# Start-up rework of the fused embedding, cross-interaction and MLP kernel: weight loads reordered across queues, first-chunk eviction shared between two engines, and the Vector engine's reductions rescheduled

A Trainium2 kernel in raw Bass, reviewed for correctness before it was run.

## The reference

~~~python
import numpy as np
import jax
import jax.numpy as jnp
def _softmax(x, axis=-1):
    return jax.nn.softmax(x, axis=axis)
def _gelu(x):
    return jax.nn.gelu(x, approximate=True)
def _silu(x):
    return jax.nn.silu(x)
def _sigmoid(x):
    return jax.nn.sigmoid(x)
def _layernorm(x, axis=-1, eps=1e-05):
    m = jnp.mean(x, axis=axis, keepdims=True)
    v = jnp.var(x, axis=axis, keepdims=True)
    return (x - m) / jnp.sqrt(v + eps)
def _scatter_add(tgt, idx, src, axis=0):
    return tgt.at[idx].add(src)
def _segment_sum(src, seg, n):
    return jax.ops.segment_sum(src, seg, n)
kernel_name = 'mk_dlrm_tower_d1_rec_r8_53687d'
def setup_inputs(seed: int=0):
    np.random.seed(seed)
    _w = jnp.asarray
    def _rec_inputs():
        import jax
        import jax.numpy as jnp
        _tk = jax.random.key(seed)
        dense_ctx = jax.random.normal(jax.random.fold_in(_tk, 190), (512, 16), jnp.float32)
        ids = jnp.stack([jax.random.randint(jax.random.fold_in(_tk, 200 + f), (512,), 0, v, jnp.int32) for f, v in enumerate([12500, 12500, 1000, 12500, 1000, 125000, 12500, 1250, 1250, 12500, 1250, 125000, 12500, 1000, 1250, 1250, 1250, 12500, 12500, 125000, 125000, 1000, 12500, 12500, 1000, 1000, 1250, 125000, 1250, 1000, 1250, 1250, 1250, 1250, 1000, 125000, 1000, 1000, 125000])], axis=1)
        tbl_0 = 0.05 * jax.random.normal(jax.random.fold_in(_tk, 500 + 0), (12500, 16), jnp.float32)
        tbl_1 = 0.05 * jax.random.normal(jax.random.fold_in(_tk, 500 + 1), (12500, 16), jnp.float32)
        tbl_2 = 0.05 * jax.random.normal(jax.random.fold_in(_tk, 500 + 2), (1000, 16), jnp.float32)
        tbl_3 = 0.05 * jax.random.normal(jax.random.fold_in(_tk, 500 + 3), (12500, 16), jnp.float32)
        tbl_4 = 0.05 * jax.random.normal(jax.random.fold_in(_tk, 500 + 4), (1000, 16), jnp.float32)
        tbl_5 = 0.05 * jax.random.normal(jax.random.fold_in(_tk, 500 + 5), (125000, 16), jnp.float32)
        tbl_6 = 0.05 * jax.random.normal(jax.random.fold_in(_tk, 500 + 6), (12500, 16), jnp.float32)
        tbl_7 = 0.05 * jax.random.normal(jax.random.fold_in(_tk, 500 + 7), (1250, 16), jnp.float32)
        tbl_8 = 0.05 * jax.random.normal(jax.random.fold_in(_tk, 500 + 8), (1250, 16), jnp.float32)
        tbl_9 = 0.05 * jax.random.normal(jax.random.fold_in(_tk, 500 + 9), (12500, 16), jnp.float32)
        tbl_10 = 0.05 * jax.random.normal(jax.random.fold_in(_tk, 500 + 10), (1250, 16), jnp.float32)
        tbl_11 = 0.05 * jax.random.normal(jax.random.fold_in(_tk, 500 + 11), (125000, 16), jnp.float32)
        tbl_12 = 0.05 * jax.random.normal(jax.random.fold_in(_tk, 500 + 12), (12500, 16), jnp.float32)
        tbl_13 = 0.05 * jax.random.normal(jax.random.fold_in(_tk, 500 + 13), (1000, 16), jnp.float32)
        tbl_14 = 0.05 * jax.random.normal(jax.random.fold_in(_tk, 500 + 14), (1250, 16), jnp.float32)
        tbl_15 = 0.05 * jax.random.normal(jax.random.fold_in(_tk, 500 + 15), (1250, 16), jnp.float32)
        tbl_16 = 0.05 * jax.random.normal(jax.random.fold_in(_tk, 500 + 16), (1250, 16), jnp.float32)
        tbl_17 = 0.05 * jax.random.normal(jax.random.fold_in(_tk, 500 + 17), (12500, 16), jnp.float32)
        tbl_18 = 0.05 * jax.random.normal(jax.random.fold_in(_tk, 500 + 18), (12500, 16), jnp.float32)
        tbl_19 = 0.05 * jax.random.normal(jax.random.fold_in(_tk, 500 + 19), (125000, 16), jnp.float32)
        tbl_20 = 0.05 * jax.random.normal(jax.random.fold_in(_tk, 500 + 20), (125000, 16), jnp.float32)
        tbl_21 = 0.05 * jax.random.normal(jax.random.fold_in(_tk, 500 + 21), (1000, 16), jnp.float32)
        tbl_22 = 0.05 * jax.random.normal(jax.random.fold_in(_tk, 500 + 22), (12500, 16), jnp.float32)
        tbl_23 = 0.05 * jax.random.normal(jax.random.fold_in(_tk, 500 + 23), (12500, 16), jnp.float32)
        tbl_24 = 0.05 * jax.random.normal(jax.random.fold_in(_tk, 500 + 24), (1000, 16), jnp.float32)
        tbl_25 = 0.05 * jax.random.normal(jax.random.fold_in(_tk, 500 + 25), (1000, 16), jnp.float32)
        tbl_26 = 0.05 * jax.random.normal(jax.random.fold_in(_tk, 500 + 26), (1250, 16), jnp.float32)
        tbl_27 = 0.05 * jax.random.normal(jax.random.fold_in(_tk, 500 + 27), (125000, 16), jnp.float32)
        tbl_28 = 0.05 * jax.random.normal(jax.random.fold_in(_tk, 500 + 28), (1250, 16), jnp.float32)
        tbl_29 = 0.05 * jax.random.normal(jax.random.fold_in(_tk, 500 + 29), (1000, 16), jnp.float32)
        tbl_30 = 0.05 * jax.random.normal(jax.random.fold_in(_tk, 500 + 30), (1250, 16), jnp.float32)
        tbl_31 = 0.05 * jax.random.normal(jax.random.fold_in(_tk, 500 + 31), (1250, 16), jnp.float32)
        tbl_32 = 0.05 * jax.random.normal(jax.random.fold_in(_tk, 500 + 32), (1250, 16), jnp.float32)
        tbl_33 = 0.05 * jax.random.normal(jax.random.fold_in(_tk, 500 + 33), (1250, 16), jnp.float32)
        tbl_34 = 0.05 * jax.random.normal(jax.random.fold_in(_tk, 500 + 34), (1000, 16), jnp.float32)
        tbl_35 = 0.05 * jax.random.normal(jax.random.fold_in(_tk, 500 + 35), (125000, 16), jnp.float32)
        tbl_36 = 0.05 * jax.random.normal(jax.random.fold_in(_tk, 500 + 36), (1000, 16), jnp.float32)
        tbl_37 = 0.05 * jax.random.normal(jax.random.fold_in(_tk, 500 + 37), (1000, 16), jnp.float32)
        tbl_38 = 0.05 * jax.random.normal(jax.random.fold_in(_tk, 500 + 38), (125000, 16), jnp.float32)
        _rk = jax.random.fold_in(_tk, 7)
        W_top1 = 0.0693375 * jax.random.normal(jax.random.fold_in(_tk, 801), (208, 512), jnp.float32)
        W_top2 = 0.0441942 * jax.random.normal(jax.random.fold_in(_tk, 802), (512, 256), jnp.float32)
        W_top3 = 0.0625 * jax.random.normal(jax.random.fold_in(_tk, 803), (256, 1), jnp.float32)
        b_top1 = jnp.zeros((512,), jnp.float32)
        b_top2 = jnp.zeros((256,), jnp.float32)
        return (dense_ctx, ids, tbl_0, tbl_1, tbl_2, tbl_3, tbl_4, tbl_5, tbl_6, tbl_7, tbl_8, tbl_9, tbl_10, tbl_11, tbl_12, tbl_13, tbl_14, tbl_15, tbl_16, tbl_17, tbl_18, tbl_19, tbl_20, tbl_21, tbl_22, tbl_23, tbl_24, tbl_25, tbl_26, tbl_27, tbl_28, tbl_29, tbl_30, tbl_31, tbl_32, tbl_33, tbl_34, tbl_35, tbl_36, tbl_37, tbl_38, W_top1, b_top1, W_top2, b_top2, W_top3)
    dense_ctx, ids, tbl_0, tbl_1, tbl_2, tbl_3, tbl_4, tbl_5, tbl_6, tbl_7, tbl_8, tbl_9, tbl_10, tbl_11, tbl_12, tbl_13, tbl_14, tbl_15, tbl_16, tbl_17, tbl_18, tbl_19, tbl_20, tbl_21, tbl_22, tbl_23, tbl_24, tbl_25, tbl_26, tbl_27, tbl_28, tbl_29, tbl_30, tbl_31, tbl_32, tbl_33, tbl_34, tbl_35, tbl_36, tbl_37, tbl_38, W_top1, b_top1, W_top2, b_top2, W_top3 = _rec_inputs()
    def _L0_rec_setup():
        import jax, jax.numpy as jnp
        import numpy as np
        key = jax.random.key(seed)
        k1, k2, k3 = jax.random.split(key, 3)
        B, F0, D = (1024, 39, 16)
        L = 128
        hash_x = jax.random.normal(k1, (B, F0, D), dtype=jnp.float32)
        W0 = jax.random.normal(k2, (F0 * F0, L), dtype=jnp.float32) * 0.05
        W1 = jax.random.normal(k3, (F0 * (L // 2), L), dtype=jnp.float32) * 0.05
        return {'hash_x': hash_x, 'W0': W0, 'W1': W1}
    _L0_rec_all = _L0_rec_setup()
    _L0_rec_in = {k: v for k, v in _L0_rec_all.items() if k in ('W0', 'W1')}
    del _L0_rec_all
    return {'dense_ctx': dense_ctx, 'ids': ids, 'tbl_0': tbl_0, 'tbl_1': tbl_1, 'tbl_2': tbl_2, 'tbl_3': tbl_3, 'tbl_4': tbl_4, 'tbl_5': tbl_5, 'tbl_6': tbl_6, 'tbl_7': tbl_7, 'tbl_8': tbl_8, 'tbl_9': tbl_9, 'tbl_10': tbl_10, 'tbl_11': tbl_11, 'tbl_12': tbl_12, 'tbl_13': tbl_13, 'tbl_14': tbl_14, 'tbl_15': tbl_15, 'tbl_16': tbl_16, 'tbl_17': tbl_17, 'tbl_18': tbl_18, 'tbl_19': tbl_19, 'tbl_20': tbl_20, 'tbl_21': tbl_21, 'tbl_22': tbl_22, 'tbl_23': tbl_23, 'tbl_24': tbl_24, 'tbl_25': tbl_25, 'tbl_26': tbl_26, 'tbl_27': tbl_27, 'tbl_28': tbl_28, 'tbl_29': tbl_29, 'tbl_30': tbl_30, 'tbl_31': tbl_31, 'tbl_32': tbl_32, 'tbl_33': tbl_33, 'tbl_34': tbl_34, 'tbl_35': tbl_35, 'tbl_36': tbl_36, 'tbl_37': tbl_37, 'tbl_38': tbl_38, 'W_top1': W_top1, 'b_top1': b_top1, 'W_top2': W_top2, 'b_top2': b_top2, 'W_top3': W_top3, 'L0_rec_W0': _L0_rec_in['W0'], 'L0_rec_W1': _L0_rec_in['W1']}
def reference(dense_ctx, ids, tbl_0, tbl_1, tbl_2, tbl_3, tbl_4, tbl_5, tbl_6, tbl_7, tbl_8, tbl_9, tbl_10, tbl_11, tbl_12, tbl_13, tbl_14, tbl_15, tbl_16, tbl_17, tbl_18, tbl_19, tbl_20, tbl_21, tbl_22, tbl_23, tbl_24, tbl_25, tbl_26, tbl_27, tbl_28, tbl_29, tbl_30, tbl_31, tbl_32, tbl_33, tbl_34, tbl_35, tbl_36, tbl_37, tbl_38, W_top1, b_top1, W_top2, b_top2, W_top3, L0_rec_W0, L0_rec_W1):
    import jax
    import jax.numpy as jnp
    def _L0_rec_ref(hash_x, W0, W1):
        import jax, jax.numpy as jnp
        import numpy as np
        x0 = hash_x
        B, F0, D = x0.shape
        L = W0.shape[1]
        z0 = jnp.einsum('bid,bjd->bdij', x0, x0).reshape(B, D, F0 * F0)
        cur0 = jax.nn.relu(jnp.einsum('bdk,kl->bld', z0, W0))
        next_h, direct0 = jnp.split(cur0, 2, axis=1)
        Fk = next_h.shape[1]
        z1 = jnp.einsum('bid,bjd->bdij', x0, next_h).reshape(B, D, F0 * Fk)
        cur1 = jax.nn.relu(jnp.einsum('bdk,kl->bld', z1, W1))
        result = jnp.concatenate([direct0, cur1], axis=1)
        return jnp.sum(result, axis=-1)
    e = jnp.stack([tbl_0[ids[:, 0]], tbl_1[ids[:, 1]], tbl_2[ids[:, 2]], tbl_3[ids[:, 3]], tbl_4[ids[:, 4]], tbl_5[ids[:, 5]], tbl_6[ids[:, 6]], tbl_7[ids[:, 7]], tbl_8[ids[:, 8]], tbl_9[ids[:, 9]], tbl_10[ids[:, 10]], tbl_11[ids[:, 11]], tbl_12[ids[:, 12]], tbl_13[ids[:, 13]], tbl_14[ids[:, 14]], tbl_15[ids[:, 15]], tbl_16[ids[:, 16]], tbl_17[ids[:, 17]], tbl_18[ids[:, 18]], tbl_19[ids[:, 19]], tbl_20[ids[:, 20]], tbl_21[ids[:, 21]], tbl_22[ids[:, 22]], tbl_23[ids[:, 23]], tbl_24[ids[:, 24]], tbl_25[ids[:, 25]], tbl_26[ids[:, 26]], tbl_27[ids[:, 27]], tbl_28[ids[:, 28]], tbl_29[ids[:, 29]], tbl_30[ids[:, 30]], tbl_31[ids[:, 31]], tbl_32[ids[:, 32]], tbl_33[ids[:, 33]], tbl_34[ids[:, 34]], tbl_35[ids[:, 35]], tbl_36[ids[:, 36]], tbl_37[ids[:, 37]], tbl_38[ids[:, 38]]], axis=1)
    z = _L0_rec_ref(e, L0_rec_W0, L0_rec_W1)
    z = z.reshape(z.shape[0], -1)
    h = jnp.concatenate([z, dense_ctx], axis=1)
    h = jnp.maximum(h @ W_top1 + b_top1, 0.0)
    h = jnp.maximum(h @ W_top2 + b_top2, 0.0)
    y = h @ W_top3
    return y
_drawn_inputs = setup_inputs
def setup_inputs(seed=0):
    import zlib
    import numpy as np
    out = dict(_drawn_inputs(seed))
    spreads = {'b_top1': (0.0, 0.8), 'b_top2': (0.0, 0.457)}
    factors = {'tbl_0': 8.0,
     'tbl_1': 8.0,
     'tbl_2': 8.0,
     'tbl_3': 8.0,
     'tbl_4': 8.0,
     'tbl_5': 8.0,
     'tbl_6': 8.0,
     'tbl_7': 8.0,
     'tbl_8': 8.0,
     'tbl_9': 8.0,
     'tbl_10': 8.0,
     'tbl_11': 8.0,
     'tbl_12': 8.0,
     'tbl_13': 8.0,
     'tbl_14': 8.0,
     'tbl_15': 8.0,
     'tbl_16': 8.0,
     'tbl_17': 8.0,
     'tbl_18': 8.0,
     'tbl_19': 8.0,
     'tbl_20': 8.0,
     'tbl_21': 8.0,
     'tbl_22': 8.0,
     'tbl_23': 8.0,
     'tbl_24': 8.0,
     'tbl_25': 8.0,
     'tbl_26': 8.0,
     'tbl_27': 8.0,
     'tbl_28': 8.0,
     'tbl_29': 8.0,
     'tbl_30': 8.0,
     'tbl_31': 8.0,
     'tbl_32': 8.0,
     'tbl_33': 8.0,
     'tbl_34': 8.0,
     'tbl_35': 8.0,
     'tbl_36': 8.0,
     'tbl_37': 8.0,
     'tbl_38': 8.0,
     'L0_rec_W1': 8.0}
    for name, (base, spread) in spreads.items():
        noise = np.random.default_rng([zlib.crc32(name.encode()), seed]).standard_normal(out[name].shape)
        drawn = base * np.exp(spread * noise) if base else spread * noise
        out[name] = jnp.asarray(drawn.astype(out[name].dtype))
    for name, factor in factors.items():
        out[name] = (out[name] * factor).astype(out[name].dtype)
    return out
~~~

## The kernel before

This version passed the check below.

~~~python
from contextlib import ExitStack
import numpy as np
import concourse.bass as bass
from concourse import mybir
ALU = mybir.AluOpType
ACT = mybir.ActivationFunctionType
AX = mybir.AxisListType
F32 = mybir.dt.float32
F32R = mybir.dt.float32r
I32 = mybir.dt.int32
U32 = mybir.dt.uint32
P = 128
B = 512
F = 39
D = 16
HALF = 64
CB = 32
N = CB * D
CHUNKS = B // CB
DENSE = 16
M1, M2 = 512, 256
STEP = 8
FR = F + 1
QUADS = 4
SLOTS = FR * CB // P
GW = SLOTS * D
T0 = 7
DUOS = [[0, 1], [2, 3], [4, 5], [6]]
ND = len(DUOS)
G = 5
T1 = G * QUADS
SPREAD = [0]
WIDE = [1, 2, 3, 4]
SPREAD_FROM = [0, 14, 16, 37]
WIDE_FROM = [[2, 6], [30, 33], [10, 18], [22, 26]]
WHOLE = 2
VT = (G - 1) * QUADS
VG = G - 1
RING = 3
RING0 = 2
BUFS = 3
def is_v(n):
    return n % G != WHOLE
def v_count(n):
    return n // G * VG + n % G + (n % G < WHOLE)
def slot1(g):
    return QUADS * (VG if g == WHOLE else g - (g > WHOLE))
def rows_of(f):
    return [2 * QUADS * (f - STEP * q) + 2 * q for q in range(QUADS) if 0 <= f - STEP * q < 2 * STEP]
def pairs():
    order = [(f, f) for f in range(F)] + [(i, j) for i in range(F) for j in range(i + 1, F)]
    return [order[P * t:P * t + P] for t in range(T0)]
def build(nc, ids, table, select, w0a, w0b, mix, w1, wt1, bt1, wt2, bt2, wt3, dense, out):
    with ExitStack() as ctx:
        def sb(name, shape, dt=F32):
            return ctx.enter_context(nc.sbuf_tensor(name, shape, dt))
        def ps(name, shape):
            return ctx.enter_context(nc.psum_tensor(name, shape, F32))
        def sem(name):
            return ctx.enter_context(nc.semaphore(name))
        ids_sb = sb("ids_sb", [P, 1 + CHUNKS, SLOTS], I32)
        rows_sb = sb("rows_sb", [P, CHUNKS, SLOTS], U32)
        found = sb("found", [P, BUFS, 3, GW])
        x_rows = nc.dram_tensor("x_rows", (BUFS, 3, FR, N), F32, kind="Internal")
        x_wide = sb("x_wide", [P, len(WIDE), QUADS * N])
        x_parts = sb("x_parts", [P, BUFS, N], F32R)
        select_sb = sb("select_sb", [P, T0 + len(SPREAD), P], F32R)
        w0 = sb("w0", [P, T0, P])
        mix_sb = sb("mix_sb", [P, T0, F])
        w1_sb = sb("w1_sb", [P, T1, P])
        w1_hi = sb("w1_hi", [P, VT, P], F32R)
        w1_lo = sb("w1_lo", [P, VT, P], F32R)
        squares = sb("squares", [P, RING0, 2, N])
        z = sb("z", [P, RING, QUADS, N])
        z_hi = sb("z_hi", [P, RING, QUADS, N], F32R)
        z_lo = sb("z_lo", [P, RING, QUADS, N], F32R)
        staging = z[:, :, :, :].rearrange("p r a n -> p (r a n)")
        select_in = staging[:, 0:(T0 + len(SPREAD)) * P]
        w0b_sb = staging[:, (T0 + len(SPREAD)) * P:(2 * T0 + len(SPREAD)) * P]
        h = sb("h", [P, 2, N])
        direct = sb("direct", [HALF, N])
        cur1 = sb("cur1", [P, N])
        feat_a = sb("feat_a", [P, B])
        feat_b = sb("feat_b", [HALF + DENSE, B])
        wt1a_sb = sb("wt1a_sb", [P, M1])
        wt1b_sb = sb("wt1b_sb", [HALF + DENSE, M1])
        wt2_sb = sb("wt2_sb", [P, M1 // P, M2])
        wt3_sb = sb("wt3_sb", [P, M2 // P])
        bt1_sb = sb("bt1_sb", [P, M1 // P])
        bt2_sb = sb("bt2_sb", [P, M2 // P])
        y_sb = sb("y_sb", [1, B])
        spread = ps("spread", [P, QUADS, N])
        sums = ps("sums", [P, 2, N])
        acc0 = ps("acc0", [P, N])
        acc1 = ps("acc1", [P, N])
        hid1_sb = sb("hid1_sb", [P, M1 // P, B])
        hid1 = [hid1_sb[:, m, :] for m in range(M1 // P)]
        hid2 = [z[:, 2, m, :] for m in range(M2 // P)]
        hid1_acc = [sums[:, 0, :], sums[:, 1, :], acc0[:, :], spread[:, 0, :]]
        hid2_acc = [spread[:, 1 + m, :] for m in range(M2 // P)]
        y_acc = spread[0:1, 3, :]
        early, late = slice(0, B - 2 * CB), slice(B - 2 * CB, B)
        ids_in = sem("ids_in")
        select_in_done = sem("select_in_done")
        w0_in = sem("w0_in")
        mix_in = sem("mix_in")
        w1_in = sem("w1_in")
        mlp_in = sem("mlp_in")
        rows_ready = sem("rows_ready")
        select_ready = sem("select_ready")
        w0_ready = sem("w0_ready")
        mixed = sem("mixed")
        w1_hi_ready = sem("w1_hi_ready")
        w1_lo_ready = sem("w1_lo_ready")
        gathered = [sem(f"gathered_{b}") for b in range(BUFS)]
        found_hi_done = sem("found_hi_done")
        found_lo_done = sem("found_lo_done")
        rows_out = [sem(f"rows_out_{b}") for b in range(BUFS)]
        placed = [sem(f"placed_{b}") for b in range(BUFS)]
        wide_in = [sem(f"wide_in_{i}") for i in range(len(WIDE))]
        summed = sem("summed")
        squared = sem("squared")
        contracted0 = sem("contracted0")
        h_ready = sem("h_ready")
        evicted0 = sem("evicted0")
        reduced0 = sem("reduced0")
        spread_done = sem("spread_done")
        multiplied = sem("multiplied")
        half_multiplied = sem("half_multiplied")
        hi_done = sem("hi_done")
        half_hi_done = sem("half_hi_done")
        lo_done = sem("lo_done")
        contracted1_hi = sem("contracted1_hi")
        contracted1 = sem("contracted1")
        evicted1 = sem("evicted1")
        reduced1 = sem("reduced1")
        hid1_done = sem("hid1_done")
        hid1_relu = sem("hid1_relu")
        hid2_done = sem("hid2_done")
        hid2_relu = sem("hid2_relu")
        y_done = sem("y_done")
        y_ready = sem("y_ready")
        out_done = sem("out_done")
        def uses(c):
            return c // BUFS + 1
        def place(queue, c, half):
            b = c % BUFS
            queue.wait_ge(rows_out[b], 16 * uses(c))
            start = x_rows[b, half, 0, 0:1]
            queue.dma_start(x_parts[half:P:2, b, :].bitcast(F32),
                            bass.AP(start.tensor, start.offset, [[N, 2 * STEP], [STEP * N, QUADS], [1, N]])
                            ).then_inc(placed[b], 16)
        block = ctx.enter_context(nc.Block())
        @block.sync
        def _(sp):
            def lay_out(c):
                b = c % BUFS
                sp.wait_ge(found_lo_done, c + 1)
                start = x_rows[b, 0, 0, 0:1]
                sp.dma_start(bass.AP(start.tensor, start.offset, [[GW, P], [FR * N, 3], [1, GW]]),
                             found[:, b, :, :]).then_inc(rows_out[b], 16)
            def widen(c, i):
                if c:
                    sp.wait_ge(multiplied, G * (c - 1) + WIDE[i] + 1)
                def spread_row(parts, t, f, count):
                    sp.dma_start(x_wide[parts, i, t * N:(t + count) * N],
                                 x_rows[c % BUFS, 2, f:f + count, :].rearrange("f n -> (f n)").unsqueeze(0)
                                 .to_broadcast([parts.stop - parts.start, count * N])).then_inc(wide_in[i], 16)
                middle, outer = WIDE_FROM[i]
                spread_row(slice(32, 96), 0, middle, QUADS)
                if WIDE[i] == WHOLE:
                    spread_row(slice(0, 32), 0, middle, 1)
                    spread_row(slice(0, 32), 1, outer + 1, QUADS - 1)
                else:
                    spread_row(slice(0, 32), 0, outer, QUADS)
                spread_row(slice(96, P), 0, outer, QUADS)
            def bring(c):
                if c >= BUFS:
                    sp.wait_ge(placed[c % BUFS], 32 * uses(c - BUFS))
                    sp.wait_ge(multiplied, G * (c - BUFS + 1))
                lay_out(c)
                if c >= BUFS:
                    sp.wait_ge(spread_done, len(SPREAD) * (c - BUFS + 1))
                    sp.wait_ge(summed, ND * (c - BUFS + 1))
                place(sp, c, 0)
                if c:
                    place(sp, c, 1)
            sp.dma_start(ids_sb[:, :, :], ids).then_inc(ids_in, 16)
            sp.dma_start(w1_sb[:, :, :], w1).then_inc(w1_in, 16)
            for dst, src in ((wt1a_sb[:, :], wt1[HALF:HALF + P, :]),
                             (wt1b_sb[0:HALF, :], wt1[0:HALF, :]),
                             (wt1b_sb[HALF:, :], wt1[HALF + P:, :]),
                             (wt2_sb[:, :, :], wt2), (wt3_sb[:, :], wt3), (bt1_sb[:, :], bt1),
                             (bt2_sb[:, :], bt2), (feat_b[HALF:, :], dense)):
                sp.dma_start(dst, src).then_inc(mlp_in, 16)
            bring(0)
            widen(0, 0)
            widen(0, 1)
            bring(1)
            widen(0, 2)
            widen(0, 3)
            widen(1, 0)
            widen(1, 1)
            bring(2)
            widen(1, 2)
            widen(1, 3)
            for c in range(1, CHUNKS - 1):
                if c + 2 < CHUNKS:
                    bring(c + 2)
                for i in range(len(WIDE)):
                    widen(c + 1, i)
            sp.wait_ge(y_ready, 1)
            sp.dma_start(out, y_sb[:, :]).then_inc(out_done, 16)
            sp.wait_ge(out_done, 16)
        @block.gpsimd
        def _(pool):
            for c in range(CHUNKS):
                b = c % BUFS
                if c < 2:
                    pool.wait_ge(rows_ready, c + 1)
                if c >= BUFS:
                    pool.wait_ge(rows_out[b], 16 * uses(c - BUFS))
                for s in range(SLOTS):
                    pool.indirect_dma_start(
                        out=found[:, b, 2, s * D:s * D + D], out_offset=None, in_=table,
                        in_offset=bass.IndirectOffsetOnAxis(ap=rows_sb[:, c, s:s + 1], axis=0)
                    ).then_inc(gathered[b], 16)
        @block.scalar
        def _(act):
            def split(c):
                b = c % BUFS
                act.wait_ge(gathered[b], 16 * SLOTS * uses(c))
                nc.scalar.activation(found[:, b, 0, :].bitcast(F32R), found[:, b, 2, :],
                                     ACT.Copy).then_inc(found_hi_done, 1)
            def square(q):
                n = len(DUOS[q % ND])
                rows = slice(0, P) if n == 2 else slice(HALF, P)
                act.wait_ge(summed, q + 1)
                if q >= RING0:
                    act.wait_ge(contracted0, q - RING0 + 1)
                nc.scalar.activation(squares[rows, q % RING0, 0:n, :], sums[rows, 0:n, :], ACT.Square).then_inc(squared, 1)
            def evict0(c):
                par = c % 2
                act.wait_ge(contracted0, ND * (c + 1))
                if c >= 2:
                    act.wait_ge(multiplied, G * (c - 1))
                nc.scalar.activation(h[0:HALF, par, :], acc0[0:HALF, :], ACT.Relu, scale=0.5).then_inc(h_ready, 1)
                nc.scalar.activation(h[HALF:P, par, :], acc0[0:HALF, :], ACT.Relu, scale=0.5).then_inc(h_ready, 1)
                if c:
                    act.wait_ge(reduced0, c)
                nc.scalar.activation(direct[:, :], acc0[HALF:P, :], ACT.Relu, scale=0.5).then_inc(evicted0, 1)
            def evict1(c):
                act.wait_ge(contracted1, G * (c + 1))
                if c:
                    act.wait_ge(reduced1, c)
                nc.scalar.activation(cur1[:, :], acc1[:, :], ACT.Relu).then_inc(evicted1, 1)
            def high_part(n):
                act.wait_ge(multiplied, n + 1)
                if n >= RING and is_v(n - RING):
                    act.wait_ge(lo_done, v_count(n - RING))
                    act.wait_ge(contracted1_hi, v_count(n - RING))
                nc.scalar.activation(z_hi[:, n % RING], z[:, n % RING], ACT.Copy).then_inc(hi_done, 1)
            def hid1_act(m, batch):
                if m == 0 and batch == early:
                    act.wait_ge(mlp_in, 16 * 8)
                act.wait_ge(hid1_done, m + 1 + (M1 // P if batch == late else 0))
                nc.scalar.activation(hid1[m][:, batch], hid1_acc[m][:, batch], ACT.Relu,
                                     bias=bt1_sb[:, m:m + 1]).then_inc(hid1_relu, 1)
            def hid2_act(m, batch):
                if m == 0 and batch == early:
                    act.wait_ge(contracted1, G * CHUNKS - 2)
                act.wait_ge(hid2_done, m + 1 + (M2 // P if batch == late else 0))
                nc.scalar.activation(hid2[m][:, batch], hid2_acc[m][:, batch], ACT.Relu,
                                     bias=bt2_sb[:, m:m + 1]).then_inc(hid2_relu, 1)
            act.wait_ge(ids_in, 16)
            act.dma_start(select_in, select).then_inc(select_in_done, 16)
            act.dma_start(w0[:, :, :], w0a).then_inc(w0_in, 16)
            act.dma_start(w0b_sb, w0b).then_inc(w0_in, 16)
            act.dma_start(mix_sb[:, :, :], mix).then_inc(mix_in, 16)
            act.wait_ge(select_in_done, 16)
            nc.scalar.activation(select_sb[:, :, :].rearrange("p t m -> p (t m)"), select_in,
                                 ACT.Copy).then_inc(select_ready, 1)
            act.wait_ge(w1_in, 16)
            nc.scalar.activation(w1_hi[:, :, :], w1_sb[:, 0:VT, :], ACT.Copy).then_inc(w1_hi_ready, 1)
            split(0)
            place(act, 0, 1)
            for d in range(ND):
                square(d)
            split(1)
            evict0(0)
            act.wait_ge(half_multiplied, 1)
            nc.scalar.activation(z_hi[:, 0, 0:2], z[:, 0, 0:2], ACT.Copy).then_inc(half_hi_done, 1)
            act.wait_ge(multiplied, 1)
            nc.scalar.activation(z_hi[:, 0, 2:], z[:, 0, 2:], ACT.Copy).then_inc(hi_done, 1)
            for c in range(CHUNKS):
                for g in range(G):
                    n = G * c + g
                    if g == 0 and c < 2:
                        square(ND * (c + 1))
                    if g == 0 and c:
                        evict1(c - 1)
                    if n == 0:
                        high_part(1)
                    if g == 0 and c < 2:
                        square(ND * (c + 1) + 1)
                    if g < 2 and c + 1 < CHUNKS:
                        square(ND * (c + 1) + 2 + g)
                    if g > 2 and 0 < c < CHUNKS - 2:
                        square(ND * (c + 2) + g - 3)
                    if 0 < n < G * CHUNKS - 1 and is_v(n + 1):
                        high_part(n + 1)
                    if g == 2 and c + 1 < CHUNKS:
                        evict0(c + 1)
                    if g == 1 and c + 2 < CHUNKS:
                        split(c + 2)
                    if c == CHUNKS - 1 and g < M1 // P:
                        hid1_act(g, early)
            for m in range(M2 // P):
                hid2_act(m, early)
            evict1(CHUNKS - 1)
            for m in range(M1 // P):
                hid1_act(m, late)
            for m in range(M2 // P):
                hid2_act(m, late)
            act.wait_ge(y_done, 2)
            nc.scalar.activation(y_sb[:, :], y_acc, ACT.Copy).then_inc(y_ready, 1)
        @block.vector
        def _(dve):
            def split(c):
                b = c % BUFS
                dve.wait_ge(found_hi_done, c + 1)
                nc.vector.tensor_tensor(found[:, b, 1, :].bitcast(F32R), found[:, b, 2, :], found[:, b, 0, :],
                                        ALU.subtract).then_inc(found_lo_done, 1)
            def multiply(n):
                c, g = n // G, n % G
                if g == 0:
                    dve.wait_ge(h_ready, 2 * (c + 1))
                if g in SPREAD:
                    dve.wait_ge(spread_done, len(SPREAD) * c + SPREAD.index(g) + 1)
                    x = spread[:, :, :]
                else:
                    dve.wait_ge(wide_in[WIDE.index(g)], 16 * (4 if g == WHOLE else 3) * (c + 1))
                    x = x_wide[:, WIDE.index(g), :].rearrange("p (t n) -> p t n", n=N)
                if n >= RING and is_v(n - RING):
                    dve.wait_ge(lo_done, v_count(n - RING))
                elif n >= RING:
                    dve.wait_ge(contracted1, n - RING + 1)
                nc.vector.tensor_tensor(z[:, n % RING], x,
                                        h[:, c % 2, :].unsqueeze(1).to_broadcast([P, QUADS, N]),
                                        ALU.mult).then_inc(multiplied, 1)
            def low_part(n):
                dve.wait_ge(hi_done, v_count(n))
                if n >= RING and is_v(n - RING):
                    dve.wait_ge(contracted1, n - RING + 1)
                nc.vector.tensor_tensor(z_lo[:, n % RING], z[:, n % RING], z_hi[:, n % RING],
                                        ALU.subtract).then_inc(lo_done, 1)
            def reduce0(c):
                dve.wait_ge(evicted0, c + 1)
                nc.vector.tensor_reduce(feat_b[0:HALF, c * CB:c * CB + CB],
                                        direct[:, :].rearrange("p (b d) -> p b d", d=D), AX.X,
                                        ALU.add).then_inc(reduced0, 1)
            def reduce1(c):
                dve.wait_ge(evicted1, c + 1)
                nc.vector.tensor_reduce(feat_a[:, c * CB:c * CB + CB],
                                        cur1[:, :].rearrange("p (b d) -> p b d", d=D), AX.X,
                                        ALU.add).then_inc(reduced1, 1)
            dve.wait_ge(ids_in, 16)
            nc.vector.tensor_tensor(rows_sb[:, 0, :], ids_sb[:, 1, :], ids_sb[:, 0, :], ALU.add).then_inc(rows_ready, 1)
            nc.vector.tensor_tensor(rows_sb[:, 1:, :], ids_sb[:, 2:, :],
                                    ids_sb[:, 0:1, :].to_broadcast([P, CHUNKS - 1, SLOTS]),
                                    ALU.add).then_inc(rows_ready, 1)
            dve.wait_ge(w0_in, 32)
            nc.vector.tensor_tensor(w0[:, :, :], w0[:, :, :], w0b_sb.rearrange("p (t m) -> p t m", m=P),
                                    ALU.add).then_inc(w0_ready, 1)
            dve.wait_ge(mixed, 1)
            nc.vector.tensor_copy(w0[0:F, 0, :], acc1[0:F, 0:P]).then_inc(w0_ready, 1)
            split(0)
            dve.wait_ge(w1_hi_ready, 1)
            nc.vector.tensor_tensor(w1_lo[:, :, :], w1_sb[:, 0:VT, :], w1_hi[:, :, :],
                                    ALU.subtract).then_inc(w1_lo_ready, 1)
            dve.wait_ge(select_ready, 1)
            split(1)
            dve.wait_ge(h_ready, 2)
            dve.wait_ge(spread_done, 1)
            nc.vector.tensor_tensor(z[:, 0, 0:2], spread[:, 0:2, :],
                                    h[:, 0, :].unsqueeze(1).to_broadcast([P, 2, N]), ALU.mult).then_inc(half_multiplied, 1)
            nc.vector.tensor_tensor(z[:, 0, 2:], spread[:, 2:, :],
                                    h[:, 0, :].unsqueeze(1).to_broadcast([P, 2, N]), ALU.mult).then_inc(multiplied, 1)
            for c in range(CHUNKS):
                for g in range(G):
                    n = G * c + g
                    if n + 1 < G * CHUNKS:
                        multiply(n + 1)
                    if n == 2:
                        split(2)
                    if is_v(n):
                        low_part(n)
                    if n == 0:
                        reduce0(0)
                    if g == 1 and 0 < c < CHUNKS - 2:
                        split(c + 2)
                    if g == 1 and c:
                        reduce1(c - 1)
                    if g == G - 1 and c + 1 < CHUNKS:
                        reduce0(c + 1)
            reduce1(CHUNKS - 1)
        @block.tensor
        def _(pe):
            def add_up(q):
                c = q // ND
                if q % ND == 0:
                    pe.wait_ge(placed[c % BUFS], 32 * uses(c))
                if q:
                    pe.wait_ge(squared, q)
                for a, t in enumerate(DUOS[q % ND]):
                    last = nc.tensor.matmul(sums[:, a, :], select_sb[:, t, :], x_parts[:, c % BUFS, :],
                                            start=True, stop=True)
                last.then_inc(summed, 1)
            def keep_busy(acc, count):
                for _ in range(count):
                    nc.tensor.matmul(acc[:, :], select_sb[:, 0, :],
                                     select_sb[:, 0:N // P, :].rearrange("p t m -> p (t m)"), start=True, stop=True)
            def contract0(q):
                c, d = q // ND, q % ND
                if d == 0 and c:
                    pe.wait_ge(evicted0, c)
                pe.wait_ge(squared, q + 1)
                rows = slice(0, P) if d < ND - 1 else slice(HALF, P)
                for a, t in enumerate(DUOS[d]):
                    last = nc.tensor.matmul(acc0[:, :], w0[rows, t, :], squares[rows, q % RING0, a, :],
                                            start=(t == 0), stop=(t == T0 - 1))
                last.then_inc(contracted0, 1)
            def spread_out(n):
                c, i = n // G, SPREAD.index(n % G)
                if i:
                    pe.wait_ge(multiplied, G * c + SPREAD[i - 1] + 1)
                elif c:
                    pe.wait_ge(multiplied, G * (c - 1) + SPREAD[-1] + 1)
                for q in range(QUADS):
                    rows = slice(32 * q, 32 * q + 32)
                    last = nc.tensor.matmul(spread[:, q, :], select_sb[rows, T0 + i, :], x_parts[rows, c % BUFS, :],
                                            start=True, stop=True)
                last.then_inc(spread_done, 1)
            def contract1_hi(n):
                c, g, r = n // G, n % G, n % RING
                if g == 0 and c:
                    pe.wait_ge(evicted1, c)
                pe.wait_ge(*((hi_done, v_count(n)) if n else (half_hi_done, 1)))
                for a in range(QUADS):
                    t = slot1(g) + a
                    if n == 0 and a == 2:
                        pe.wait_ge(hi_done, 1)
                    nc.tensor.matmul(acc1[:, :], w1_hi[:, t, :], z_hi[:, r, a, :], start=(t == 0), stop=False)
                    last = nc.tensor.matmul(acc1[:, :], w1_lo[:, t, :], z_hi[:, r, a, :], start=False, stop=False)
                last.then_inc(contracted1_hi, 1)
            def contract1_lo(n):
                g, r = n % G, n % RING
                pe.wait_ge(lo_done, v_count(n))
                for a in range(QUADS):
                    last = nc.tensor.matmul(acc1[:, :], w1_hi[:, slot1(g) + a, :], z_lo[:, r, a, :],
                                            start=False, stop=(g == G - 1 and a == QUADS - 1))
                last.then_inc(contracted1, 1)
            def contract1_whole(n, beside):
                r = n % RING
                pe.wait_ge(multiplied, n + 1)
                nc.tensor.matmul(acc1[:, :], w1_sb[0:HALF, VT, :], z[0:HALF, r, 0, :], start=False, stop=False)
                if beside is not None:
                    contract0(beside)
                for a in range(1, QUADS):
                    last = nc.tensor.matmul(acc1[:, :], w1_sb[:, VT + a, :], z[:, r, a, :],
                                            start=False, stop=False)
                last.then_inc(contracted1, 1)
            def hid1_of(m, batch):
                cols = slice(m * P, m * P + P)
                if m == 0 and batch == early:
                    pe.wait_ge(mlp_in, 16 * 8)
                    pe.wait_ge(reduced0, CHUNKS - 2)
                    pe.wait_ge(reduced1, CHUNKS - 2)
                    pe.wait_ge(squared, ND * CHUNKS)
                if m == 2 and batch == early:
                    pe.wait_ge(evicted0, CHUNKS)
                if m == 3 and batch == early:
                    pe.wait_ge(multiplied, G * (CHUNKS - 1) + SPREAD[-1] + 1)
                if batch == late:
                    pe.wait_ge(hid1_relu, m + 1)
                nc.tensor.matmul(hid1_acc[m][:, batch], wt1b_sb[:, cols], feat_b[:, batch],
                                 start=True, stop=False)
                nc.tensor.matmul(hid1_acc[m][:, batch], wt1a_sb[:, cols], feat_a[:, batch],
                                 start=False, stop=True).then_inc(hid1_done, 1)
            def hid2_of(m, batch):
                if batch == late:
                    pe.wait_ge(hid2_relu, m + 1)
                for k in range(M1 // P):
                    if m == 0:
                        pe.wait_ge(hid1_relu, k + 1 + (M1 // P if batch == late else 0))
                    last = nc.tensor.matmul(hid2_acc[m][:, batch], wt2_sb[:, k, m * P:m * P + P], hid1[k][:, batch],
                                            start=(k == 0), stop=(k == M1 // P - 1))
                last.then_inc(hid2_done, 1)
            def y_of(batch):
                for k in range(M2 // P):
                    pe.wait_ge(hid2_relu, k + 1 + (M2 // P if batch == late else 0))
                    last = nc.tensor.matmul(y_acc[:, batch], wt3_sb[:, k:k + 1], hid2[k][:, batch],
                                            start=(k == 0), stop=(k == M2 // P - 1))
                last.then_inc(y_done, 1)
            pe.wait_ge(w0_ready, 1)
            pe.wait_ge(mix_in, 16)
            for t in range(T0):
                last = nc.tensor.matmul(acc1[0:F, 0:P], mix_sb[:, t, :], w0[:, t, :],
                                        start=(t == 0), stop=(t == T0 - 1))
            last.then_inc(mixed, 1)
            pe.wait_ge(select_ready, 1)
            keep_busy(acc0, 36)
            add_up(0)
            spread_out(0)
            pe.wait_ge(w0_ready, 2)
            for d in range(ND):
                if d + 1 < ND:
                    add_up(d + 1)
                contract0(d)
            keep_busy(acc1, 14)
            pe.wait_ge(w1_in, 16)
            pe.wait_ge(w1_lo_ready, 1)
            add_up(ND)
            contract1_hi(0)
            add_up(ND + 1)
            contract0(ND)
            contract1_lo(0)
            contract1_hi(1)
            add_up(ND + 2)
            contract0(ND + 1)
            contract1_lo(1)
            add_up(ND + 3)
            contract0(ND + 2)
            contract1_whole(2, ND + 3)
            spread_out(G)
            contract1_hi(3)
            contract1_lo(3)
            contract1_hi(4)
            for c in range(1, CHUNKS):
                for g in range(G):
                    n = G * c + g
                    if n == G:
                        add_up(2 * ND)
                    if g == 0:
                        contract1_lo(n - 1)
                    if n == G:
                        add_up(2 * ND + 1)
                        contract0(2 * ND)
                    if (n + 2) % G in SPREAD and n + 2 < G * CHUNKS:
                        spread_out(n + 2)
                    if g < 2 and c + 1 < CHUNKS:
                        add_up(ND * (c + 1) + 2 + g)
                        contract0(ND * (c + 1) + 1 + g)
                    if g > 2 and c + 2 < CHUNKS:
                        add_up(ND * (c + 2) + g - 3)
                    if g == G - 1 and c + 2 < CHUNKS:
                        contract0(ND * (c + 2))
                    if n >= G * (CHUNKS - 1) - 1:
                        m = n - G * (CHUNKS - 1) + 1
                        if m < M1 // P:
                            hid1_of(m, early)
                        else:
                            hid2_of(m - M1 // P, early)
                    if g and is_v(n - 1):
                        contract1_lo(n - 1)
                    if n and is_v(n):
                        contract1_hi(n)
                    elif n:
                        contract1_whole(n, ND * (c + 1) + ND - 1 if c + 1 < CHUNKS else None)
            contract1_lo(G * CHUNKS - 1)
            y_of(early)
            pe.wait_ge(reduced0, CHUNKS)
            pe.wait_ge(reduced1, CHUNKS)
            for m in range(M1 // P):
                hid1_of(m, late)
            for m in range(M2 // P):
                hid2_of(m, late)
            y_of(late)
def layout(inputs):
    ids = np.ascontiguousarray(inputs["ids"]).astype(np.int32)
    tables = [np.ascontiguousarray(inputs[f"tbl_{f}"]) for f in range(F)]
    fields = list(range(F)) + [F - 1]
    starts = np.cumsum([0] + [t.shape[0] for t in tables])[fields].astype(np.int32)
    by_slot = np.zeros((P, 1 + CHUNKS, SLOTS), np.int32)
    by_slot[:, 0] = np.repeat(starts, CB).reshape(P, SLOTS)
    for c in range(CHUNKS):
        by_slot[:, 1 + c] = ids[c * CB:c * CB + CB, fields].T.reshape(P, SLOTS)
    from_w0 = np.asarray(inputs["L0_rec_W0"]).reshape(F, F, P)
    w0a, w0b = np.zeros((2, T0 * P, P), np.float32)
    select = np.zeros((P, T0 + len(SPREAD), P), np.float32)
    mix = np.zeros((T0 * P, F), np.float32)
    for t, tile_pairs in enumerate(pairs()):
        for r, (i, j) in enumerate(tile_pairs, HALF if t == T0 - 1 else 0):
            w0a[t * P + r] = from_w0[i, j]
            if i != j:
                w0b[t * P + r] = from_w0[j, i]
            for f in (i, j):
                row = rows_of(f)[0]
                select[row:row + 2, t, r] = 1.0
                mix[t * P + r, f] = -1.0 if i != j else 2.0
    w1 = np.zeros((P, T1, P), np.float32)
    from_w1 = np.asarray(inputs["L0_rec_W1"]).reshape(F, HALF, P)
    for i, g in enumerate(SPREAD):
        for q in range(QUADS):
            for a in range(2):
                f = SPREAD_FROM[q] + 2 * i + a
                row = [r for r in rows_of(f) if r // 32 == q][0]
                select[row:row + 2, T0 + i, HALF * a:HALF * a + HALF] = 1.0
                w1[HALF * a:HALF * a + HALF, slot1(g) + q] = from_w1[f]
    for i, g in enumerate(WIDE):
        middle, outer = WIDE_FROM[i]
        for k in range(QUADS):
            first = g == WHOLE and k == 0
            for p in range(HALF if first else P):
                f = (middle if first or 32 <= p < 96 else outer) + k
                w1[p, slot1(g) + k] = from_w1[f, p % HALF]
    def by_tile(a):
        return np.ascontiguousarray(a.reshape(T0, P, -1).transpose(1, 0, 2))
    return {
        "ids": by_slot,
        "table": np.concatenate(tables),
        "select": select.reshape(P, (T0 + len(SPREAD)) * P),
        "w0a": by_tile(w0a),
        "w0b": by_tile(w0b).reshape(P, T0 * P),
        "mix": by_tile(mix),
        "w1": w1,
        "wt1": np.asarray(inputs["W_top1"]),
        "bt1": np.ascontiguousarray(np.asarray(inputs["b_top1"]).reshape(M1 // P, P).T),
        "wt2": np.ascontiguousarray(np.asarray(inputs["W_top2"]).reshape(M1 // P, P, M2).transpose(1, 0, 2)),
        "bt2": np.ascontiguousarray(np.asarray(inputs["b_top2"]).reshape(M2 // P, P).T),
        "wt3": np.ascontiguousarray(np.asarray(inputs["W_top3"]).reshape(M2 // P, P).T),
        "dense": np.ascontiguousarray(np.asarray(inputs["dense_ctx"]).T),
    }
def kernel(**inputs):
    import concourse.bacc as bacc
    from concourse.bass_utils import run_bass_kernel_spmd
    nc = bacc.Bacc("TRN2", target_bir_lowering=False, num_devices=1)
    arrays, args = {}, []
    for name, a in layout(inputs).items():
        arrays[f"in_{name}_dram"] = a
        args.append(nc.dram_tensor(f"in_{name}_dram", a.shape, mybir.dt.from_np(a.dtype), kind="ExternalInput").ap())
    args.append(nc.dram_tensor("out_0_dram", (1, B), F32, kind="ExternalOutput").ap())
    build(nc, *args)
    got = run_bass_kernel_spmd(nc, [arrays], core_ids=[0]).results[0]["out_0_dram"]
    return got.reshape(B, 1)
~~~

## The change

The change shortens the start-up and removes stalls from the Vector engine's steady loop. The first-layer weights `w0a` and `w0b` are loaded from the sync queue ahead of `w1`, and the MLP weights, needed only at the end, are loaded after the first chunks have been laid out. For chunk 0 the two copies of `h` are produced side by side, the lower half by the Scalar engine and the upper half by the Vector engine. The reductions into `feat_a` and `feat_b` move to places in the loop where their inputs should already be ready.

~~~diff
--- before.py
+++ after.py
@@ -185,15 +185,11 @@
                 place(sp, c, 0)
                 if c:
                     place(sp, c, 1)
             sp.dma_start(ids_sb[:, :, :], ids).then_inc(ids_in, 16)
+            sp.dma_start(w0[:, :, :], w0a).then_inc(w0_in, 16)
+            sp.dma_start(w0b_sb, w0b).then_inc(w0_in, 16)
             sp.dma_start(w1_sb[:, :, :], w1).then_inc(w1_in, 16)
-            for dst, src in ((wt1a_sb[:, :], wt1[HALF:HALF + P, :]),
-                             (wt1b_sb[0:HALF, :], wt1[0:HALF, :]),
-                             (wt1b_sb[HALF:, :], wt1[HALF + P:, :]),
-                             (wt2_sb[:, :, :], wt2), (wt3_sb[:, :], wt3), (bt1_sb[:, :], bt1),
-                             (bt2_sb[:, :], bt2), (feat_b[HALF:, :], dense)):
-                sp.dma_start(dst, src).then_inc(mlp_in, 16)
             bring(0)
             widen(0, 0)
             widen(0, 1)
             bring(1)
@@ -203,8 +199,14 @@
             widen(1, 1)
             bring(2)
             widen(1, 2)
             widen(1, 3)
+            for dst, src in ((wt1a_sb[:, :], wt1[HALF:HALF + P, :]),
+                             (wt1b_sb[0:HALF, :], wt1[0:HALF, :]),
+                             (wt1b_sb[HALF:, :], wt1[HALF + P:, :]),
+                             (wt2_sb[:, :, :], wt2), (wt3_sb[:, :], wt3), (bt1_sb[:, :], bt1),
+                             (bt2_sb[:, :], bt2), (feat_b[HALF:, :], dense)):
+                sp.dma_start(dst, src).then_inc(mlp_in, 16)
             for c in range(1, CHUNKS - 1):
                 if c + 2 < CHUNKS:
                     bring(c + 2)
                 for i in range(len(WIDE)):
@@ -244,9 +246,10 @@
                 act.wait_ge(contracted0, ND * (c + 1))
                 if c >= 2:
                     act.wait_ge(multiplied, G * (c - 1))
                 nc.scalar.activation(h[0:HALF, par, :], acc0[0:HALF, :], ACT.Relu, scale=0.5).then_inc(h_ready, 1)
-                nc.scalar.activation(h[HALF:P, par, :], acc0[0:HALF, :], ACT.Relu, scale=0.5).then_inc(h_ready, 1)
+                if c:
+                    nc.scalar.activation(h[HALF:P, par, :], acc0[0:HALF, :], ACT.Relu, scale=0.5).then_inc(h_ready, 1)
                 if c:
                     act.wait_ge(reduced0, c)
                 nc.scalar.activation(direct[:, :], acc0[HALF:P, :], ACT.Relu, scale=0.5).then_inc(evicted0, 1)
             def evict1(c):
@@ -273,10 +276,8 @@
                 nc.scalar.activation(hid2[m][:, batch], hid2_acc[m][:, batch], ACT.Relu,
                                      bias=bt2_sb[:, m:m + 1]).then_inc(hid2_relu, 1)
             act.wait_ge(ids_in, 16)
             act.dma_start(select_in, select).then_inc(select_in_done, 16)
-            act.dma_start(w0[:, :, :], w0a).then_inc(w0_in, 16)
-            act.dma_start(w0b_sb, w0b).then_inc(w0_in, 16)
             act.dma_start(mix_sb[:, :, :], mix).then_inc(mix_in, 16)
             act.wait_ge(select_in_done, 16)
             nc.scalar.activation(select_sb[:, :, :].rearrange("p t m -> p (t m)"), select_in,
                                  ACT.Copy).then_inc(select_ready, 1)
@@ -379,8 +380,10 @@
             nc.vector.tensor_tensor(w1_lo[:, :, :], w1_sb[:, 0:VT, :], w1_hi[:, :, :],
                                     ALU.subtract).then_inc(w1_lo_ready, 1)
             dve.wait_ge(select_ready, 1)
             split(1)
+            dve.wait_ge(contracted0, ND)
+            nc.vector.tensor_scalar(h[HALF:P, 0, :], acc0[0:HALF, :], 0.5, 0.0, ALU.mult, ALU.max).then_inc(h_ready, 1)
             dve.wait_ge(h_ready, 2)
             dve.wait_ge(spread_done, 1)
             nc.vector.tensor_tensor(z[:, 0, 0:2], spread[:, 0:2, :],
                                     h[:, 0, :].unsqueeze(1).to_broadcast([P, 2, N]), ALU.mult).then_inc(half_multiplied, 1)
@@ -388,22 +391,24 @@
                                     h[:, 0, :].unsqueeze(1).to_broadcast([P, 2, N]), ALU.mult).then_inc(multiplied, 1)
             for c in range(CHUNKS):
                 for g in range(G):
                     n = G * c + g
+                    if g == G - 1 and 0 < c < CHUNKS - 1:
+                        reduce0(c + 1)
+                        reduce1(c - 1)
                     if n + 1 < G * CHUNKS:
                         multiply(n + 1)
-                    if n == 2:
-                        split(2)
                     if is_v(n):
                         low_part(n)
-                    if n == 0:
+                    if n == 2:
                         reduce0(0)
+                        split(2)
+                    if n == G + 1:
+                        reduce0(1)
                     if g == 1 and 0 < c < CHUNKS - 2:
                         split(c + 2)
-                    if g == 1 and c:
+                    if g == 1 and c == CHUNKS - 1:
                         reduce1(c - 1)
-                    if g == G - 1 and c + 1 < CHUNKS:
-                        reduce0(c + 1)
             reduce1(CHUNKS - 1)
         @block.tensor
         def _(pe):
             def add_up(q):
@@ -501,16 +506,17 @@
                     pe.wait_ge(hid2_relu, k + 1 + (M2 // P if batch == late else 0))
                     last = nc.tensor.matmul(y_acc[:, batch], wt3_sb[:, k:k + 1], hid2[k][:, batch],
                                             start=(k == 0), stop=(k == M2 // P - 1))
                 last.then_inc(y_done, 1)
+            pe.wait_ge(select_ready, 1)
             pe.wait_ge(w0_ready, 1)
             pe.wait_ge(mix_in, 16)
             for t in range(T0):
                 last = nc.tensor.matmul(acc1[0:F, 0:P], mix_sb[:, t, :], w0[:, t, :],
                                         start=(t == 0), stop=(t == T0 - 1))
             last.then_inc(mixed, 1)
-            pe.wait_ge(select_ready, 1)
-            keep_busy(acc0, 36)
+            pe.wait_ge(found_hi_done, 1)
+            keep_busy(acc0, 21)
             add_up(0)
             spread_out(0)
             pe.wait_ge(w0_ready, 2)
             for d in range(ND):
~~~

## The check

The check is the build for the chip, then a run in the instruction-level simulator with its race detector on. The run must end, and the outputs must be finite and agree with the reference within bounds. The ways it can end:

A. it passes
B. a data race: two accesses to the same memory (SBUF, PSUM or DRAM) that nothing orders, a PSUM bank conflict among them
C. a semaphore race: a wait that different increments can meet, or an increment or clear that is not ordered with a wait and can change what the wait sees
D. deadlock or hang: instructions wait on each other for ever, whether the build finds the cycle, the simulator stops, or the run times out
E. NaN or inf turns up in an output or on the way
F. wrong values: finite, but they differ from the reference by more than the check allows
G. a read of memory that was never written or still holds another tile's data, or an access out of bounds
H. the build refuses the kernel: no space, an operand or instruction that the hardware rules do not allow, or a check of the builder such as low-precision accumulation
I. the chip stops the program with an error

## The review, before the run

**Shared eviction of `acc0` in chunk 0 (least trust).** ACT reads `acc0[0:HALF, :]` after `act.wait_ge(contracted0, ND * (c + 1))`. DVE reads the same partitions after `dve.wait_ge(contracted0, ND)`. Nothing orders the two reads, so they probably overlap in one bank and in quadrants 0 and 1.

As data this is harmless, because both only read. The Trainium skill's page "PSUM — Partial Sum Buffer" says that a ScalarE read against a VectorE read on one bank and quadrant also collides on silicon. If the detector treats every same-bank pair as a conflict, this line fails. If it needs at least one write, the line passes. The earlier version has no unordered ACT/DVE pair on a bank, so it does not settle the question.

**Write after that DVE read.** `evicted0` covers only ACT's reads. The next writer of `acc0` is `contract0(ND)`. PE issues `contract1_hi(0)` before it, which waits for `half_hi_done`. That follows `half_multiplied`, which follows the DVE `tensor_scalar` in DVE order and through `h_ready`. This is ordered.

**`h_ready`.** Chunk 0 gets one increment from ACT and one from DVE. Later chunks get two from ACT, so `2 * (c + 1)` still holds. ACT's increments for chunk 1 come after its wait on `half_multiplied`, which follows DVE's wait for 2. Only the two intended increments can meet that wait.

**`h` reuse.** `evict0(2)` overwrites parity 0 after `multiplied >= 5`, so after all chunk-0 products. Safe.

**`reduce0` count.** Chunk 0 runs at n=2, chunk 1 at n=6, and chunks 2 to 15 at g=4 of c=1 to 14. That is sixteen, in order. `evict0(1)` needs `reduced0 >= 1`. ACT reaches it after `high_part(3)`, which needs `multiply(3)`, and DVE issues that just before `reduce0(0)`. `evict0(2)` needs `reduce0(1)` at n=6, which needs only `evict0(1)`. No cycle.

**`reduce1` count.** Chunks 0 to 13 run at g=4 of c=1 to 14, 14 at c=15 g=1, and 15 after the loop. That is sixteen, in order. `evict1(c)` at (c+1, 0) waits for `reduced1 >= c`, met by `reduce1(c-1)` at (c, 4), or at (15, 1) for c=15.

**g=4 stall.** `reduce0(c + 1)` now precedes `multiply(5c + 5)`. It needs `evict0(c+1)`, which ACT issues at g=2 after `contract1_whole(5c+2, ...)`. That waits for `multiply(5c+2)`, and the `contract0` inside it for `squared`; neither needs `multiply(5c + 5)`. No cycle.

**Early MLP.** At n=74 PE waits for `reduced1 >= 14`, which is `reduce1(13)` at DVE (14, 4). DVE needs `evict1(13)`, `evict0(15)` and `low_part(73)` first. All of these depend on PE work before n=74.

**Moved loads.** `w0_in` still totals 32, and `w0b_sb` in `z[:, 0, 2:]` is consumed by DVE before it overwrites that slot. `select_in` lies in `z[:, 0, 0:2]` and is covered by `select_ready`. `mlp_in` still totals 128, and both PE and ACT wait for it before any use. SP reaches those loads after `multiplied >= 5`.

**PE start.** `mixed` is signalled before the new `found_hi_done` wait. `split(0)` on ACT does not need PE, so no cycle. `keep_busy` only writes `acc0`, and `contract0(0)` restarts it with `start=True`.

**Values and legality.** Multiplying by 0.5 and then taking max with 0.0 equals Relu with scale 0.5. The instruction has one PSUM input, 64 partitions starting at 0 and at 64, and immediate scalars. It is fp32 throughout, and no read precedes its write.

Everything except the read pair is closed by a semaphore. Two reads carry no data hazard, so passing is the likelier outcome.

A 0.60, B 0.30, C 0.03, D 0.03, E 0.005, F 0.01, G 0.005, H 0.015, I 0.005
Forecast: A

## The result

The version failed with a data race.

~~~text
PsumBankConflict: PSUM bank conflict (core 0): Activation READ(acc0) and the earlier DVE READ(acc0) both use PSUM bank 6, partitions 0-31, and nothing orders them: the earlier instruction is DVE instruction #8 and engine Activation is only synchronized with DVE instructions through #5. Two engines may not access one 2048-byte PSUM bank within the same 32-partition quadrant at the same time, reads included and whether or not their bytes overlap (here partitions 0-63 on DVE and 0-63 on Activation): the bank is one single-ported RAM per partition and the hardware does not arbitrate. On trn2 the NEFF runs to completion and NRT reports TRAINIUM_NC_ERROR_TYPE_PSUM_COLLISION (NRT_EXEC_COMPLETED_WITH_ERR, code 1004), a colliding read can return corrupted data and a colliding Activation or DVE write is mostly dropped; measured for every pairing of a PE write, an Activation read or write and a DVE read or write in one block, clean across quadrants and across banks. Order the two with a semaphore wait, or put them on different banks. (neuron-cc's scheduler fences such pairs, in a pass concourse does not run; Tile serializes the accesses to each PSUM bank.)
Prior Instruction I-1619 : DVE TensorScalarPtr wait:S[contracted0]>=4 out=[dt.float32@h_set+65536:[[1024, 64], [1, 512]]] in=[dt.float32@acc0_set:[[512, 64], [1, 512]], 0.5, 0] op0=AluOpType.mult reverse0=False op1=AluOpType.max reverse1=False apply_transpose=False is_tensor_scalar_addr=False is_scalar_tensor_tensor=False is_tensor_tensor_scan=False negate_second_output=False  update:S[h_ready]++1
Current Instruction I-1004 : ACT Activation wait:S[contracted0]>=4 out=[dt.float32@h_set:[[1024, 64], [1, 512]]] in=[dt.float32@acc0_set:[[512, 64], [1, 512]], 0, 0.5, 0] func=ActivationFunctionType.Relu  update:S[h_ready]++1
~~~

## The repair

A later version passed the same check. Against the failing version:

~~~diff
--- before.py
+++ after.py
@@ -247,8 +247,7 @@
                 if c >= 2:
                     act.wait_ge(multiplied, G * (c - 1))
                 nc.scalar.activation(h[0:HALF, par, :], acc0[0:HALF, :], ACT.Relu, scale=0.5).then_inc(h_ready, 1)
-                if c:
-                    nc.scalar.activation(h[HALF:P, par, :], acc0[0:HALF, :], ACT.Relu, scale=0.5).then_inc(h_ready, 1)
+                nc.scalar.activation(h[HALF:P, par, :], acc0[0:HALF, :], ACT.Relu, scale=0.5).then_inc(h_ready, 1)
                 if c:
                     act.wait_ge(reduced0, c)
                 nc.scalar.activation(direct[:, :], acc0[HALF:P, :], ACT.Relu, scale=0.5).then_inc(evicted0, 1)
@@ -381,8 +380,6 @@
                                     ALU.subtract).then_inc(w1_lo_ready, 1)
             dve.wait_ge(select_ready, 1)
             split(1)
-            dve.wait_ge(contracted0, ND)
-            nc.vector.tensor_scalar(h[HALF:P, 0, :], acc0[0:HALF, :], 0.5, 0.0, ALU.mult, ALU.max).then_inc(h_ready, 1)
             dve.wait_ge(h_ready, 2)
             dve.wait_ge(spread_done, 1)
             nc.vector.tensor_tensor(z[:, 0, 0:2], spread[:, 0:2, :],
~~~

## Which parts matter

Each of these was run through the same check:

- only the part of the repair at lines 250 to 251 (from `if c:`) of the failing version: failed with a data race, as before
- only the part of the repair at lines 384 to 385 (from `dve.wait_ge(contracted0, ND)`) of the failing version: deadlocked ("DeadlockException: Deadlock detected! / simulate(): machine quiescent with 27 timeline(s) still parked — deadlock: /   core 0 I-1007: parked on SemWait { wait: SyncWait { sync_type: semaphore, id: 135, ant_name: Some("half_multiplied"), wait_mode: sem_ge_imm, wait_value: Some(1), wait_reg: None }, receive_overhead_ns: 8 }")

## Why

The fault is an unordered pair of reads of one PSUM bank by two engines. In chunk 0 the version divides the two copies of `h` between engines. ACT, in `evict0(0)`, keeps `h[0:HALF, par, :]` from `acc0[0:HALF, :]` and skips the upper copy through the new `if c:`. DVE makes that copy with `nc.vector.tensor_scalar(h[HALF:P, 0, :], acc0[0:HALF, :], 0.5, 0.0, ALU.mult, ALU.max)`.

Both instructions read `acc0` partitions 0-63, which are quadrants 0 and 1. `spread` fills four banks and `sums` two, so `acc0` is bank 6, as the message says. Both wait on the same value, `contracted0` at 4 (`ND` is 4). One PE increment therefore releases both, and neither waits for the other.

The numbers in the message can be counted. DVE's instructions in order are the two `rows_sb` adds, the `w0` add, the `w0` copy, `split(0)`, the `w1_lo` subtract, `split(1)` and the new `tensor_scalar`. That makes `split(0)` #5 and the `tensor_scalar` #8.

ACT knows DVE through #5 because `lay_out(0)` on SP waits for `found_lo_done`, and ACT's `place(act, 0, 1)` waits for the `rows_out` that follows. Nothing carries #8 to ACT before its read. In the other direction, DVE's `dve.wait_ge(h_ready, 2)` comes after its own read, so it does not put that read behind ACT's.

ACT's other read of `acc0` in chunk 0, `acc0[HALF:P, :]` into `direct`, lies in quadrants 2 and 3 and does not meet DVE's.

The repair deletes the DVE wait and `tensor_scalar`, and makes ACT's second activation unconditional again. With one engine left reading `acc0` there, the pair is gone. This cures the hazard and does not merely hide it. The price is that the two copies run one after the other on ACT.

The partial runs show that the two edits play different parts. Restoring only the ACT line leaves DVE's read, and the run still fails with a data race. The pair it reported is not printed.

Deleting only the DVE lines removes the read but leaves one `h_ready` increment in chunk 0. In DVE code order, `dve.wait_ge(h_ready, 2)` stands before the multiply that increments `half_multiplied`. In ACT code order, `evict0(0)` gives the single increment, then comes `act.wait_ge(half_multiplied, 1)`, and the next `h_ready` increments are in `evict0(1)`, later still. DVE waits for ACT's later increment and ACT waits for DVE's later multiply, which is the printed deadlock on `half_multiplied`. So the DVE deletion removes the conflict, and the ACT line keeps the `h_ready` count whole.

The moved `w0` and MLP loads, the rescheduled `reduce0`, `reduce1` and `split(2)`, the moved `select_ready` wait and the shorter `keep_busy` all stay in the version that passed. They have nothing to do with the failure.

Another ordering would keep DVE's copy and have it wait for `h_ready` at 1, which only ACT's first activation can supply at that point. Not run.

## On a chip

The harm would be real on a chip if the two reads overlap, which nothing prevents, since one semaphore value releases both. The Trainium skill's page "PSUM — Partial Sum Buffer" reports that a ScalarE read with a VectorE read on one bank and quadrant raised PSUM_COLLISION on every execute measured, with colliding readers mostly getting wrong data, and the tool message says that a colliding read can return corrupted data. Here that could corrupt chunk 0's `h`; no chip run of this kernel is shown.

## The review in hindsight

The review found the exact pair, quoted both waits, said that nothing orders them, and called the place the least trusted. It still chose A at 0.60 against 0.30 for B.

The step that went wrong is "As data this is harmless, because both only read", repeated at the end as "Two reads carry no data hazard, so passing is the likelier outcome." This applies the rule for shared bytes to a bank that the hardware does not arbitrate. The next sentence of the review cites the skill page for reads colliding, and that page also says colliding readers mostly return wrong data, so "harmless" was already contradicted.

The review left the verdict to whether the detector counts reads. Option B itself names a PSUM bank conflict as one kind of data race, which spoke against a rule that needs a write.

With the order already shown to be missing and quadrants 0 and 1 shared, B should have been the forecast. The semaphore counts in the rest of the review show no error that bears on the result.

## What to carry to other kernels

When work on a PSUM tile is split between ScalarE and VectorE, look for a semaphore between the two engines for every bank and 32-partition quadrant they share, even if both only read. Two waits on the same producer's count order each reader after the producer, not the readers against each other. When such a split is undone, restore the semaphore increments together with the instruction: removing only the second reader here left a wait one increment short and deadlocked.
